# A change to a kernel

A Trainium2 kernel in raw Bass. Each change is traced through the code before it is run; then its result is given, and at the end why.

## The kernel

This version passes the check below. Parts that the changes do not touch are left out, as marked.

~~~python
from contextlib import ExitStack
import concourse.bass as bass
from concourse import mybir
F32 = mybir.dt.float32
BF16 = mybir.dt.bfloat16
I32 = mybir.dt.int32
ALU = mybir.AluOpType
ACT = mybir.ActivationFunctionType
AX = mybir.AxisListType.X
P = 128
EPS = 1e-5
NEG = -1e30
BAD_ROW = 1 << 20
class Chain:
    def __init__(self, eng, sem):
        self.eng, self.sem, self.n = eng, sem, 0
    def after(self, ins):
        ins.then_inc(self.sem, 1)
        self.n += 1
    def sync(self):
        self.eng.wait_ge(self.sem, self.n)
    def link(self, ins):
        self.after(ins)
        self.sync()
    def restart(self):
        self.sync()
        self.eng.sem_clear(self.sem)
        self.n = 0
def build(nc, d, out, sorted0, sorted1, ydram):
    B, S, C = d["L0_attn_x"].shape
    E = d["L0_ffn_router_w"].shape[0]
    F = d["L1_ffn_w1"].shape[2]
    NK = d["L0_attn_Wk"].shape[0]
    LAT = d["L1_attn_wgq"].shape[1]
    H, LH, HD, W, NL = 16, 8, 8, 32, 64
    T = S // P
    NT = B * T
    FC = F // P
    ROW = C + 2
    NT0 = sorted0.shape[0] // P
    NT1 = sorted1.shape[0] // P
    NT1U = NT1 - 1
    NB = S // W
    G = 4
# ... lines 45 to 49 left out
    y_v = ydram.rearrange("(k n p) c -> p k n c", p=P, k=2)
    ctx = ExitStack()
    with ctx:
        def sb(name, shape, dt=F32):
            return ctx.enter_context(nc.sbuf_tensor(name, shape, dt))
        def sem(name):
            return ctx.enter_context(nc.semaphore(name))
        x_all = sb("x_all", [P, NT, C])
        xr_all = sb("xr_all", [P, NT, ROW])
        xnT_all = sb("xnT_all", [C, B * (W + S)])
        w2 = sb("w2", [P, E * FC, C])
        b1T = sb("b1T", [P, E * FC])
        b2_bc = sb("b2_bc", [P, E, C])
# ... lines 63 to 66 left out
        ident = sb("ident", [P, P])
# ... lines 68 to 114 left out
        gate = sb("gate", [P, 2, NT])
# ... lines 116 to 125 left out
        expert = sb("expert", [P, 2, NT1], I32)
# ... lines 127 to 132 left out
        SPACE = 20620
        arena = sb("arena", [P, SPACE + E * F])
        w1 = arena[:, SPACE:SPACE + E * F].rearrange("p (e f) -> p e f", e=E)
        at, limit = [0], [SPACE]
        def start_views(n=0):
            at[0] = n
        def view(n, parts=P, dt=F32):
            a = arena[0:parts, at[0]:at[0] + n]
            at[0] += n
            assert at[0] <= limit[0], at[0]
            return a if dt == F32 else a.bitcast(dt)
        psum = ctx.enter_context(nc.psum_tensor("psum", [P, 8, 512], F32))
# ... lines 145 to 151 left out
        s_chain = sem("s_chain")
# ... lines 153 to 158 left out
        s_phase = sem("s_phase")
# ... lines 160 to 166 left out
        s_rt = sem("s_rt")
        s_rex = sem("s_rex")
        s_rps = sem("s_rps")
        s_slot = sem("s_slot")
        s_sc = sem("s_sc")
# ... lines 172 to 177 stand in the diff
            eng.drain().then_inc(s_phase, 1)
            eng.wait_ge(s_phase, 3 * n)
        def xnT(b, lo=0, hi=S):
            return xnT_all[:, b * (W + S) + W + lo:b * (W + S) + W + hi]
# ... lines 182 to 190 left out
        def load_list(eng, sem_, pairs):
            for dst, src in pairs:
                eng.dma_start(dst, src).then_inc(sem_, 16)
        def x_loads(sp):
            for b in range(B):
                sp.dma_start(x_all[:, b * T:(b + 1) * T, :], x_v[:, b * T:(b + 1) * T, :]).then_inc(s_x[b], 16)
# ... lines 197 to 214 left out
        def late_loads(sp):
            def prefill(dst, sem_):
                v = dst.rearrange("(n p) c -> p n c", p=P)
                sp.dma_start(v, pre_row.unsqueeze(1).to_broadcast([P, dst.shape[0] // P, ROW])).then_inc(sem_, 16)
# ... lines 219 to 389 left out
        def norm_dve(v, layer):
            def statistics(i):
                ch = Chain(v, s_chain)
                tiles = [i * 2 * T + t for t in range(2 * T)]
                if layer:
                    for t, n in enumerate(tiles):
                        if t % T == 0:
                            v.wait_ge(s_yl[t // T], 16 * (i + 1))
                        xt = flat(x_all, n)
# ... lines 399 to 415 left out
                v.tensor_scalar(rs, rs, 1.0 / C, EPS, ALU.mult, ALU.add).then_inc(s_stat, 1)
                ch.restart()
            def rows(i):
                ch = Chain(v, s_chain)
                m, rs = (a[:, i * 2 * T:(i + 1) * 2 * T] for a in (mean, rstd))
                v.wait_ge(s_root, NP2 * layer + i + 1)
# ... lines 422 to 424 left out
                for b in (2 * i, 2 * i + 1):
                    for t in range(T):
                        n = b * T + t
                        ins = v.tensor_scalar(xr_all[:, n, 0:C], flat(x_all, n), rstd[:, n:n + 1], mean[:, n:n + 1],
                                              ALU.mult, ALU.add)
                    ins.then_inc(s_xn, 1)
# ... lines 431 to 440 left out
            v.wait_ge(s_lg, B * (layer + 1))
# ... lines 442 to 447 left out
        def norm_pe(pe, layer):
            def stage(pe, prev, cur):
# ... lines 450 to 458 left out
                if prev:
                    b = batch(prev)
                    pe.wait_ge(s_xT, b + (B * layer + 1))
# ... lines 462 to 466 left out
        def norm_act(act, layer):
            def root(i):
                rs = rstd[:, i * 2 * T:(i + 1) * 2 * T]
                act.wait_ge(s_stat, i + (NP2 * layer + 1))
                act.activation(rs, rs, ACT.Sqrt).then_inc(s_root, 1)
            def channels(i):
                for b in (2 * i, 2 * i + 1):
                    act.wait_ge(s_tp, B * layer + b + 1)
                    act.activation(xnT(b), psum[:, b % 2, :], ACT.Copy).then_inc(s_xT, 1)
            root(0)
            root(1)
# ... lines 478 to 486 stand in the diff
            ch = Chain(v, s_chain)
            nt = NT1 if layer else NT0
            v.wait_ge(s_lgu, layer + 1)
            ch.link(v.tensor_reduce(top[:, :], lg[:, :, :], AX, ALU.max))
            ch.after(v.tensor_tensor(ra[:, :, :], lg[:, :, :], bc_e(top[:, :]), ALU.subtract))
            ch.sync()
            v.engine_nop().then_inc(s_rt, 1)
# ... lines 494 to 509 left out
            v.engine_nop().then_inc(s_rt, 1)
            v.wait_ge(s_rex, layer + 1)
# ... lines 512 to 517 left out
            v.wait_ge(s_rps, layer + 1)
# ... lines 519 to 522 left out
            step = 1
# ... lines 524 to 531 left out
            v.engine_nop().then_inc(s_rt, 1)
# ... lines 533 to 538 left out
            step = 1
# ... lines 540 to 559 left out
        def routing_act(act, layer):
            act.wait_ge(s_rt, 3 * layer + 1)
            act.activation(ex[:, :, :], ra[:, :, :], ACT.Exp).then_inc(s_rex, 1)
        def routing_pe(pe, layer):
            pe.wait_ge(s_rt, 3 * layer + 2)
            m = mb[:, :, :].rearrange("p t e -> p (t e)")
            pe.matmul(psum[:, 6, 0:NT * E], lower[:, :], m, start=True, stop=True)
            pe.matmul(psum[:, 7, 0:NT * E], onesb[:, 0:P], m, start=True, stop=True).then_inc(s_rps, 1)
        def scatter_pool(g, layer, choice, dst):
# ... lines 569 to 574 stand in the diff
                elif t < 2 * B:
                    g.wait_ge(a_zqr, 2 + t // 2)
                g.indirect_dma_start(out=dst, out_offset=bass.IndirectOffsetOnAxis(ap=slot[:, choice, t:t + 1], axis=0),
                                     in_=xr_all[:, t, :], in_offset=None, bounds_check=dst.shape[0] - 1,
                                     oob_is_err=False).then_inc(s_sc, 16)
# ... lines 580 to 621 left out
        (g_xTp, g_xTr, g_yp, g_yr) = (sem(n) for n in "g_xTp g_xTr g_yp g_yr".split())
# ... lines 623 to 635 left out
        def group_load(sp, g):
# ... lines 637 to 643 left out
            for j in range(4):
                e = sp.value_load(expert[0:1, 0, 4 * g + j:4 * g + j + 1], min_val=0, max_val=E - 1)
                sp.dma_start(g_w[g % 2][:, j, :, :].rearrange("p a c -> p (a c)"),
                             mix0_e[:, bass.ds(e, 1), :, :].rearrange("p o a c -> p (o a c)")).then_inc(
# ... lines 648 to 690 left out
        def group_pool(g, n):
# ... lines 692 to 697 left out
            for j in range(4):
                g.indirect_dma_start(out=ydram, out_offset=bass.IndirectOffsetOnAxis(
                    ap=g_id[r][:, j:j + 1], axis=0), in_=g_y[r][:, j, :], in_offset=None,
                    bounds_check=ydram.shape[0] - 1, oob_is_err=False).then_inc(g_sc[r], 16)
# ... lines 702 to 826 left out
        def state_act(act, three, two, one, mid, behind):
# ... lines 828 to 832 left out
            if three:
                b, r = batch(three), three[0] % 2
                act.wait_ge(b_rl, b + 1)
                for t in range(T):
                    ins = act.activation(a_on[:, t, :], a_o[r][:, t, :], ACT.Identity, bias=a_nb[:, t:t + 1],
                                         scale=a_rl[:, t:t + 1])
# ... lines 839 to 847 left out
            if one:
                b, r = batch(one), one[0] % 2
                act.wait_ge(b_g, b + 1)
                act.activation(a_G.rearrange("p k c -> p (k c)"), psum[:, 0, 0:2 * NG],
                               ACT.Copy).then_inc(b_gs, 1)
# ... lines 853 to 857 left out
        def state_dve(v, three, two, one, mid, behind):
            ch = Chain(v, s_chain)
            if three:
                v.wait_ge(b_sq, batch(three) + 1)
                ch.link(v.reciprocal(a_rl[:, :], a_ve[:, :]))
                v.scalar_tensor_tensor(out=a_nb[:, :], in0=mv4[:, :, 0], scalar=-1.0, in1=a_rl[:, :], op0=ALU.mult,
                                       op1=ALU.mult).then_inc(b_rl, 1)
# ... lines 865 to 869 left out
            if two:
# ... lines 871 to 879 left out
                v.tensor_tensor(a_bd, a_s[:, 0, :], bmask[:, :, :].rearrange("p h e -> p (h e)"),
                                ALU.mult).then_inc(b_bd, 1)
# ... lines 882 to 884 left out
            if one:
                b, r = batch(one), one[0] % 2
                v.scalar_tensor_tensor(out=a_kh[r].rearrange("p t k (h e) -> p (t k h) e", e=HD),
                                       in0=a_uk[:, bass.ds(b * 2 * S, 2 * S)].rearrange("p (n e) -> p n e", e=HD),
                                       scalar=1.0, in1=a_kn[:, :].unsqueeze(2).to_broadcast([P, NKN, HD]),
                                       op0=ALU.add, op1=ALU.mult).then_inc(b_kh, 1)
# ... lines 891 to 913 left out
        def state_pool(g, three, two, one, mid, behind):
            if three:
# ... lines 916 to 918 left out
                xb = x_all[:, bass.ds(b * T, T), :]
                g.tensor_tensor(xb, xb, a_w.rearrange("p (t c) -> p t c", t=T), ALU.add).then_inc(b_xu, 1)
# ... lines 921 to 923 left out
        def states(eng, stage):
# ... lines 925 to 928 left out
            for k in range(B + 2):
                mid, behind = None, None
                if k > FIRST and nxt <= NGR:
                    mid, nxt = nxt, nxt + 1
                if (k - FIRST) % 2 == (1 if k > FIRST else 0) and k >= FIRST and nxt < NGR:
# ... lines 934 to 1062 stand in the diff
            for b in range(B):
                if b >= 2:
                    sp.wait_ge(s_yu, b - 1)
                sp.dma_start(yl[b % 2], y_v[:, 0, b * T:(b + 1) * T, :]).then_inc(s_yl[b % 2], 16)
        start_views()
        W2 = 2 * W
        XP = W + S
        HE = G * (HD + 1)
        c_kz = [view(G * XP).rearrange("p (h n) -> p h n", h=G) for _ in range(2)]
        c_gq = [view(S) for _ in range(2)]
# ... lines 1073 to 1085 stand in the diff
        c_t = [view(T * 2 * H).rearrange("p (a n) -> p a n", a=2) for _ in range(2)]
        c_mx = view(H)
        c_lmx = view(LH)
        c_rs = view(2 * H)
        c_lrs = view(2 * LH)
        c_v = [view((NB + 1) * G * HE).rearrange("p (n g h e) -> p n g h e", n=NB + 1, g=G, h=G) for _ in range(2)]
        c_q = [mix0[:, k * S:(k + 1) * S] for k in range(2)]
# ... lines 1093 to 1095 left out
        first = ["Q", "K", "V", "G", "GX", "GQ"]
        even = ["L0", "L1", "T0", "T1", "-remT", "LT0", "LT1", "-remo", "O0", "+Q", "+K"]
        odd = ["L2", "L3", "T2", "T3", "-cbT", "LT2", "LT3", "O1", "-out", "+V", "+G", "+GX", "+GQ"]
        def ring_uses():
            seq = [(n, 0) for n in first]
            for b in range(B):
                for n in even + odd:
                    owner = b + (n[0] == "+") - (n[0] == "-")
                    if 0 <= owner < B:
# ... lines 1105 to 1110 stand in the diff
        (c_init, c_xpr, c_sr, c_sxr, c_pr, c_lpr, c_cbr) = (
            sem(n) for n in "c_init c_xpr c_sr c_sxr c_pr c_lpr c_cbr".split())
        def slot_of(name, b):
            k = uses_of[name, b]
            return psum[:, 4 + k % 4, :], r_rdy[k % 4], r_free[k % 4], k // 4 + 1
        def filled(eng, name, b):
            o, rdy, free, n = slot_of(name, b)
            eng.wait_ge(rdy, n)
            return o, free
        def emptied(eng, name, b):
            _, _, free, n = slot_of(name, b)
            eng.wait_ge(free, n)
        def attn1_init(g):
            ch = Chain(g, s_pool)
            g.sem_clear(s_pool)
            g.wait_ge(s_phase, 3)
            for r in range(2):
                g.wait_ge(g_sc[r], 64 * (NGR // 2))
            step = S // NL
            for r in range(2):
# ... lines 1131 to 1141 left out
                ch.link(g.memset(c_v[r], 0.0))
                for h in range(G):
                    ch.link(g.memset(c_v[r][W * h:W * h + W, :, :, h, HD:HD + 1], 1.0))
# ... lines 1145 to 1151 stand in the diff
                    pe.wait_ge(free, n - 1)
                return o, rdy
            def project(name, b):
# ... lines 1155 to 1182 left out
            def scores(u):
# ... lines 1184 to 1249 left out
            def remote(name, b):
# ... lines 1251 to 1263 left out
                elif name == "cbT":
                    pe.wait_ge(c_cbr, b + 1)
                    o, rdy = begin(name, b)
                    for t in range(T):
                        mm = pe.transpose(o[:, t * P:(t + 1) * P], c_cb[:, t * C:(t + 1) * C], ident[:, :])
                else:
                    emptied(pe, "cbT", b)
                    o, rdy = begin(name, b)
                    for t in range(T):
# ... lines 1273 to 1286 stand in the diff
                transposes(b, 1)
                remote("remT", b - 1)
                scores(2 * b + 1)
                latent_transposes(b, 0)
                latent_transposes(b, 1)
                remote("remo", b - 1)
# ... lines 1293 to 1299 left out
                scores(2 * b + 2)
                remote("cbT", b - 1)
                latent_transposes(b, 2)
                latent_transposes(b, 3)
                values(b, 1)
# ... lines 1305 to 1313 stand in the diff
                    act.activation(c_q[b % 2], o, ACT.Copy).then_inc(free, 1)
            def keys(b):
                if b < B:
                    o, free = filled(act, "K", b)
                    for h in range(G):
                        ins = act.activation(c_kz[b % 2][:, h, W:XP], o, ACT.Copy, scale=head_m[:, h:h + 1])
                    ins.then_inc(free, 1)
            def window_values(b):
                if b < B:
                    o, free = filled(act, "V", b)
                    for h in range(G):
                        row = slice(W * h, W * h + W)
                        ins = act.activation(c_v[b % 2][row, 1:NB + 1, :, h, 0:HD],
                                             o[row, :].rearrange("p (n g e) -> p n g e", n=NB, g=G), ACT.Copy)
                    ins.then_inc(free, 1)
            def gates(b):
                if b < B:
                    o, free = filled(act, "G", b)
                    act.activation(c_t[b % 2].rearrange("p a n -> p (a n)"), o[:, 0:T * 2 * H], ACT.Tanh,
                                   scale=0.5).then_inc(free, 1)
            def pooled_rows(b):
                if b < B:
                    act.wait_ge(c_xpr, 2 * b + 1)
                    act.activation(c_xp8.rearrange("p (n h) -> p n h", h=LH),
                                   c_xp.unsqueeze(2).to_broadcast([C, NL, LH]), ACT.Copy).then_inc(c_xpr, 1)
            def latent_queries(b):
                if b < B:
                    o, free = filled(act, "GQ", b)
                    act.activation(c_gq[b % 2][0:LAT, :], o[0:LAT, :], ACT.Copy).then_inc(free, 1)
            def probs(b, t):
                if b >= B:
                    return
                j = b * T + t
                act.wait_ge(c_sxr, j + 1)
                if j >= 2:
                    filled(act, f"T{(t - 2) % T}", b - (t < 2))
                act.activation(c_p[t % 2], c_sx[t % 2], ACT.Exp).then_inc(c_pr, 1)
            def latent_probs(b, t):
                emptied(act, f"L{t}", b)
                n = (t + 1) * P
                act.activation(c_lp[t % 2][:, 0:n], c_lsx[t % 2][:, 0:n], ACT.Exp).then_inc(c_lpr, 1)
            def latent_turned(b, t):
                o, free = filled(act, f"LT{t}", b)
                n = (t + 1) * P
                act.activation(c_lpT[t % 2][:, 0:n], o[:, 0:n], ACT.Copy).then_inc(free, 1)
            def remote(name, b):
                if b >= 0:
# ... lines 1361 to 1376 stand in the diff
                latent_turned(b, 0)
                latent_turned(b, 1)
                probs(b, 2)
                probs(b, 3)
                queries(b + 1)
                keys(b + 1)
                pooled_rows(b + 1)
                latent_probs(b, 2)
                latent_probs(b, 3)
                remote("cbT", b - 1)
                latent_turned(b, 2)
                latent_turned(b, 3)
                probs(b + 1, 0)
                probs(b + 1, 1)
# ... lines 1391 to 1399 stand in the diff
                    v.tensor_reduce(c_xp, xnT(b).rearrange("p (n e) -> p n e", n=NL), AX, ALU.add).then_inc(c_xpr, 1)
            def latent_operands(b):
                if b < B:
                    o, free = filled(v, "GX", b)
                    v.tensor_tensor(c_gk[b % 2][0:LAT, :, :],
                                    o[0:LAT, G * LAT:G * LAT + NL].unsqueeze(2).to_broadcast([LAT, NL, LH]),
                                    gk_m[:, 0:LH].unsqueeze(1).to_broadcast([LAT, NL, LH]), ALU.mult)
                    v.tensor_tensor(c_gv[b % 2][:, :, :, 0:HD],
                                    o[:, 0:G * LAT].rearrange("p (j h e) -> p j h e", j=G, h=LH),
                                    gm[:, :].unsqueeze(1).unsqueeze(3).to_broadcast([P, G, LH, HD]),
                                    ALU.mult).then_inc(free, 1)
            def window_softmax(u):
                if u >= 2 * B:
                    return
                v.wait_ge(c_sr, u + 1)
                for tt in range(2):
                    j = 2 * u + tt
                    sv = psum[:, 0:G, tt * 256:(tt + 1) * 256].rearrange("p g (h c m) -> p g h c m", h=G, c=2)
                    cur = sv[:, :, :, 1, :]
                    ch.link(v.copy_predicated(cur, later[:, :].bitcast(I32).unsqueeze(1).unsqueeze(1)
                                              .to_broadcast([P, G, G, W]), sv[:, :, :, 0, :]))
                    mx = c_mx.rearrange("p (g h) -> p g h", g=G)
                    ch.link(v.tensor_reduce(mx, cur, AX, ALU.max))
                    if j >= 2:
                        v.wait_ge(c_pr, j - 1)
                    v.tensor_tensor(c_sx[tt].rearrange("p (g h m) -> p g h m", g=G, h=G), cur,
                                    mx.unsqueeze(3).to_broadcast([P, G, G, W]), ALU.subtract).then_inc(c_sxr, 1)
                    v.wait_ge(c_sxr, j + 1)
            def latent_softmax(b, t):
                o, free = filled(v, f"L{t}", b)
                n = (t + 1) * 16
                sv = o[:, 0:n * LH].rearrange("p (n h) -> p n h", h=LH)
# ... lines 1432 to 1435 left out
                v.tensor_tensor(c_lsx[t % 2][:, 0:n * LH].rearrange("p (n h) -> p n h", h=LH), sv,
                                c_lmx.unsqueeze(1).to_broadcast([P, n, LH]), ALU.subtract).then_inc(free, 1)
                v.wait_ge(free, slot_of(f"L{t}", b)[3])
            def split(b, t):
                o, free = filled(v, f"T{t}", b)
                ov = o.rearrange("p (g q) -> p g q", g=G)
                for part, m in ((c_pp, m_prev), (c_pc, m_cur)):
                    ins = v.tensor_tensor(part[t % 2].rearrange("p (g q) -> p g q", g=G), ov,
                                          m[:, :, :].rearrange("p k q -> p (k q)").unsqueeze(1).to_broadcast([P, G, P]),
                                          ALU.mult)
                ins.then_inc(free, 1)
            def normalise(b, s):
                o, free = filled(v, f"O{s}", b)
# ... lines 1449 to 1458 left out
                v.tensor_tensor(c_rem[:, 2 * s * LAT:2 * (s + 1) * LAT].rearrange("p (n e) -> p n e", e=HD),
                                lv[:, :, 0:HD], c_lrs.unsqueeze(2).to_broadcast([P, 2 * LH, HD]),
                                ALU.mult).then_inc(free, 1)
                v.wait_ge(free, slot_of(f"O{s}", b)[3])
            def joined(b):
                if b < 0:
                    return
                o, free = filled(v, "remo", b)
                v.scalar_tensor_tensor(out=c_cb.rearrange("p (n e) -> p n e", e=HD),
                                       in0=c_t[b % 2][:, 1, :].unsqueeze(2).to_broadcast([P, T * H, HD]), scalar=1.0,
                                       in1=o.rearrange("p (n e) -> p n e", e=HD), op0=ALU.add,
                                       op1=ALU.mult).then_inc(free, 1)
                v.wait_ge(free, slot_of("remo", b)[3])
                v.tensor_tensor(c_cb, c_cb, c_lg, ALU.add).then_inc(c_cbr, 1)
            def onto_stream(b):
# ... lines 1474 to 1486 stand in the diff
                split(b, 1)
                joined(b - 1)
                window_softmax(2 * b + 1)
                normalise(b, 0)
                pooled(b + 1)
                latent_softmax(b, 2)
                latent_softmax(b, 3)
                split(b, 2)
                split(b, 3)
                window_softmax(2 * b + 2)
# ... lines 1497 to 1559 stand in the diff
            x_loads(sp)
            late_loads(sp)
            group_loads(sp)
            sp.wait_ge(s_phase, 3)
            sp.wait_ge(b_xu, 1 + B)
            y0_loads(sp)
            sp.dma_start(w1, d["L1_ffn_w1"].rearrange("e h f -> h e f")).then_inc(s_w3, 16)
            sp.wait_ge(s_phase, 9)
# ... lines 1568 to 1572 left out
        def _(g):
# ... lines 1574 to 1577 left out
            attn1_init(g)
            scatter_pool(g, 1, 0, sorted1)
# ... lines 1580 to 1585 stand in the diff
            norm_act(act, 0)
            routing_act(act, 0)
# ... lines 1588 to 1590 left out
            phase_end(act, 1)
            norm_act(act, 1)
# ... lines 1593 to 1602 stand in the diff
                         (a_nsu, 2), (a_nsq, 1), (a_red, 1), (b_w, 1), (b_xu, 1), (g_yr, 1)]:
                v.sem_inc(s, n)
            norm_dve(v, 0)
            routing_dve(v, 0)
# ... lines 1607 to 1610 left out
            phase_end(v, 1)
            v.wait_ge(s_sc, 16 * NT)
            v.wait_ge(b_xu, 1 + B)
# ... lines 1614 to 1624 stand in the diff
            pe.wait_ge(s_seta, 1)
            norm_pe(pe, 0)
# ... lines 1627 to 1630 left out
            routing_pe(pe, 0)
# ... lines 1632 to 1636 left out
            phase_end(pe, 1)
            pe.wait_ge(s_stat, NP2 + 1)
            unused_products(pe, 28)
            norm_pe(pe, 1)
            phase_end(pe, 2)
# ... lines 1642 to 1651 stand in the diff
        "L1_attn_wgk", "L1_attn_wgv", "L1_attn_r_out_w", "L1_attn_gate_local_w", "L1_attn_gate_remote_w",
        "L1_attn_w_out", "L1_ffn_gate_w", "L1_ffn_w1", "L1_ffn_b1", "L1_ffn_w2", "L1_ffn_b2"]
def kernel(**inputs):
# ... lines 1655 to 1663 left out
    shape = inputs["L0_attn_x"].shape
# ... lines 1665 to 1668 left out
    sorted1 = nc.dram_tensor("sorted1", (2 * rows + experts * P, shape[2] + 2), F32, kind="Internal").ap()
    ydram = nc.dram_tensor("ydram", (2 * rows, shape[2]), F32, kind="Internal").ap()
# ... lines 1671 to 1673 left out
~~~

## The check

Each version is built for the chip and then run in the instruction-level simulator with its race detector on. The run must end, and the outputs must be finite and agree with the reference within bounds. A version can fail by a data race, a semaphore race, a deadlock, NaN or inf, wrong values, a read of memory that it has not written, or a refusal by the build. The simulator fills memory that was never written with NaN and refuses most reads of bytes that still belong to an earlier tile.

## Change 1, to the kernel above

~~~diff
--- before.py
+++ after.py
@@ -172,6 +172,7 @@
         s_out = sem("s_out")
         s_alone = sem("s_alone")
         s_l1 = sem("s_l1")
+        s_ids = sem("s_ids")
         def alone(eng):
             eng.sem_inc(s_alone, 1)
         def phase_end(eng, n):
@@ -478,9 +479,9 @@
             if not layer:
                 setup_act(act)
             for i in range(NP2):
+                channels(i)
                 if i + 2 < NP2:
                     root(i + 2)
-                channels(i)
         def bc_e(a):
             return a.unsqueeze(2).to_broadcast([P, NT, E])
         def routing_dve(v, layer):
@@ -569,6 +570,9 @@
             g.wait_ge(s_slot, layer + 1)
             g.wait_ge(s_xn, B * (layer + 1))
             g.wait_ge(s_pre[layer], 16)
+            if layer and not choice:
+                g.tensor_copy(xr_all[:, :, C:C + 1], gate[:, 0, :].unsqueeze(2)).then_inc(s_ids, 1)
+                g.wait_ge(s_ids, 1)
             for t in range(NT):
                 if layer:
                     g.wait_ge(c_sxr, (choice * NT + t) // 3 + 1)
@@ -934,129 +938,6 @@
                     behind, nxt = nxt, nxt + 1
                 stage(eng, one_of(k - 2), one_of(k - 1), one_of(k), mid, behind)
             assert nxt == NGR + 1
-        start_views()
-        RING = 8
-        FX = 4
-        f_xb = [view(FX * ROW).rearrange("p (j c) -> p j c", j=FX) for _ in range(RING // FX)]
-        f_x = [f_xb[r // FX][:, r % FX, :] for r in range(RING)]
-        f_y = [view(C) for _ in range(RING)]
-        f_xT = [view(P) for _ in range(2)]
-        f_w1 = [view(F) for _ in range(4)]
-        f_hT = [view(F) for _ in range(4)]
-        f_id = [sb(f"f_id{r}", [P, 1], I32) for r in range(RING)]
-        f_xTp, f_xTr, f_hp, f_hTr, f_yp, f_yr, f_idr = (
-            sem(n) for n in "f_xTp f_xTr f_hp f_hTr f_yp f_yr f_idr".split())
-        f_ld = [sem(f"f_ld{h}") for h in range(RING // FX)]
-        f_sc = [sem(f"f_sc{r}") for r in range(RING)]
-        f_w = [sem(f"f_w{r}") for r in range(4)]
-        def steps(lead, lag, step):
-            for k in range(-lead, NT1 + lag):
-                step(k)
-        def tile(k, off):
-            n = k + off
-            return (n, n // RING, n % RING) if 0 <= n < NT1U else None
-        def rows_here(eng, rr, u):
-            eng.wait_ge(f_ld[rr // FX], (u + 1) * 16)
-        def expert_of(eng, k):
-            return eng.value_load(expert[0:1, 1, bass.ds(k, 1)], min_val=0, max_val=E - 1)
-        def ffn_sp(sp):
-            sv = sorted1.rearrange("(n p) c -> p n c", p=P)
-            def step(k):
-                t = tile(k, -2)
-                if t:
-                    n, u, rr = t
-                    e = expert_of(sp, n)
-                    if n >= 4:
-                        sp.wait_ge(f_hp, n - 3)
-                    sp.dma_start(f_w1[rr % 4], w1[:, bass.ds(e, 1), :].rearrange("p a f -> p (a f)")).then_inc(
-                        f_w[rr % 4], 16)
-                if k % FX == 0 and k < NT1:
-                    h = k // FX % 2
-                    if k >= RING:
-                        sp.wait_ge(f_xTp, k - FX)
-                        sp.wait_ge(f_idr, k - FX)
-                    sp.dma_start(f_xb[h], sv[:, k:k + FX, :]).then_inc(f_ld[h], 16)
-            steps(0, 2, step)
-        def ffn_pe(pe):
-            def step(k):
-                t = tile(k, 1)
-                if t:
-                    n, u, rr = t
-                    rows_here(pe, rr, u)
-                    pe.transpose(psum[:, rr % 2, 0:P], f_x[rr][:, 0:C], ident[:, :]).then_inc(f_xTp, 1)
-                t = tile(k, 0)
-                if t:
-                    n, u, rr = t
-                    pe.wait_ge(f_xTr, n + 1)
-                    pe.wait_ge(f_w[rr % 4], (u * 2 + (rr // 4 + 1)) * 16)
-                    for j in range(FC):
-                        mm = pe.matmul(psum[:, 2 + rr % 2, j * P:(j + 1) * P], f_w1[rr % 4][:, j * P:(j + 1) * P],
-                                       f_xT[rr % 2], start=True, stop=True)
-                    mm.then_inc(f_hp, 1)
-                t = tile(k, -2)
-                if t:
-                    n, u, rr = t
-                    e = expert_of(pe, n)
-                    pe.wait_ge(f_hTr, n + 1)
-                    if n >= 2:
-                        pe.wait_ge(f_yr, n - 1)
-                    for j in range(FC):
-                        mm = pe.matmul(psum[:, 6 + rr % 2, 0:C], f_hT[rr % 4][:, j * P:(j + 1) * P],
-                                       w2[:, bass.ds(e * FC + j, 1), :].rearrange("p a f -> p (a f)"),
-                                       start=(j == 0), stop=(j == FC - 1))
-                    mm.then_inc(f_yp, 1)
-            steps(1, 2, step)
-        def ffn_act(act):
-            def step(k):
-                t = tile(k, 1)
-                if t:
-                    n, u, rr = t
-                    act.wait_ge(f_xTp, n + 1)
-                    act.activation(f_xT[rr % 2], psum[:, rr % 2, 0:P], ACT.Copy).then_inc(f_xTr, 1)
-                t = tile(k, 0)
-                if t:
-                    n, u, rr = t
-                    e = expert_of(act, n)
-                    act.wait_ge(f_hp, n + 1)
-                    for j in range(FC):
-                        ins = act.activation(f_hT[rr % 4][:, j * P:(j + 1) * P],
-                                             psum[:, 2 + rr % 2, j * P:(j + 1) * P], ACT.Relu,
-                                             bias=b1T[:, bass.ds(e * FC + j, 1)])
-                    ins.then_inc(f_hTr, 1)
-            steps(1, 0, step)
-        def ffn_dve(v):
-            def step(k):
-                t = tile(k, 1)
-                if t:
-                    n, u, rr = t
-                    rows_here(v, rr, u)
-                    if u:
-                        v.wait_ge(f_sc[rr], u * 16)
-                    v.tensor_copy(f_id[rr][:, :], f_x[rr][:, C + 1:C + 2].bitcast(I32)).then_inc(f_idr, 1)
-                t = tile(k, -2)
-                if t:
-                    n, u, rr = t
-                    e = expert_of(v, n)
-                    v.wait_ge(f_yp, n + 1)
-                    if u:
-                        v.wait_ge(f_sc[rr], u * 16)
-                    v.tensor_tensor(f_y[rr], psum[:, 6 + rr % 2, 0:C],
-                                    b2_bc[:, bass.ds(e, 1), :].rearrange("p a f -> p (a f)"),
-                                    ALU.add).then_inc(f_yr, 1)
-            steps(1, 2, step)
-        def ffn_pool(g):
-            def step(k):
-                t = tile(k, 0)
-                if t:
-                    n, u, rr = t
-                    g.wait_ge(f_idr, n + 1)
-                    alone(g)
-                    g.wait_ge(f_yr, n + 1)
-                    alone(g)
-                    g.indirect_dma_start(out=ydram, out_offset=bass.IndirectOffsetOnAxis(
-                        ap=f_id[rr][:, :], axis=0), in_=f_y[rr], in_offset=None,
-                        bounds_check=ydram.shape[0] - 1, oob_is_err=False).then_inc(f_sc[rr], 16)
-            steps(0, 0, step)
         def y0_loads(sp):
             for r in range(2):
                 sp.wait_ge(g_sc[r], 64 * (NGR // 2))
@@ -1073,13 +954,15 @@
         c_gk = [view(LH * NL).rearrange("p (n h) -> p n h", h=LH) for _ in range(2)]
         c_gv = [view(G * LH * (HD + 1)).rearrange("p (j h e) -> p j h e", j=G, h=LH) for _ in range(2)]
         c_lg = view(S)
+        c_p = [view(512) for _ in range(2)]
+        between = at[0]
         c_lsx = [view(512) for _ in range(2)]
         c_sx = [view(512) for _ in range(2)]
-        c_p = [view(512) for _ in range(2)]
         c_pp = [view(512) for _ in range(2)]
         c_pc = [view(512) for _ in range(2)]
         c_lp = [view(512) for _ in range(2)]
         c_lpT = [view(512) for _ in range(2)]
+        between_end = at[0]
         c_rem = view(T * LAT)
         c_rT = view(T * LAT)
         c_xp = view(NL)
@@ -1105,6 +988,8 @@
                         seq.append((n.lstrip("+-"), owner))
             seq += [(n, B - 1) for n in ("remT", "remo", "cbT", "out")]
             return {use: k for k, use in enumerate(seq)}
+        M1 = 5
+        z_add = [sem(f"z_add{b}") for b in range(B)]
         uses_of = ring_uses()
         r_rdy = [sem(f"r_rdy{n}") for n in range(4)]
         r_free = [sem(f"r_free{n}") for n in range(4)]
@@ -1145,7 +1030,7 @@
                 ch.link(g.tensor_copy(c_gv[r][:, :, :, HD:HD + 1],
                                       gm[:, :].unsqueeze(1).unsqueeze(3).to_broadcast([P, G, LH, 1])))
             g.engine_nop().then_inc(c_init, 1)
-        def attn1_pe(pe):
+        def attn1_pe(pe, lo, hi):
             def begin(name, b):
                 o, rdy, free, n = slot_of(name, b)
                 if n > 1:
@@ -1273,14 +1158,15 @@
                         mm = pe.matmul(o[:, t * C:(t + 1) * C], c_cbT[:, t * P:(t + 1) * P], wout[:, :], start=True,
                                        stop=True)
                 mm.then_inc(rdy, 1)
-            for name in first:
-                project(name, 0)
-            emptied(pe, "V", 0)
-            emptied(pe, "G", 0)
-            routing_pe(pe, 1)
-            scores(0)
-            pe.wait_ge(s_rt, 6)
-            for b in range(B):
+            if lo == 0:
+                for name in first:
+                    project(name, 0)
+                emptied(pe, "V", 0)
+                emptied(pe, "G", 0)
+                routing_pe(pe, 1)
+                scores(0)
+                pe.wait_ge(s_rt, 6)
+            for b in range(lo, hi):
                 latent_scores(b, 0)
                 latent_scores(b, 1)
                 transposes(b, 0)
@@ -1305,9 +1191,10 @@
                 remote("out", b - 1)
                 for name in ("V", "G", "GX", "GQ"):
                     project(name, b + 1)
-            for name in ("remT", "remo", "cbT", "out"):
-                remote(name, B - 1)
-        def attn1_act(act):
+            if hi == B:
+                for name in ("remT", "remo", "cbT", "out"):
+                    remote(name, B - 1)
+        def attn1_act(act, lo, hi):
             def queries(b):
                 if b < B:
                     o, free = filled(act, "Q", b)
@@ -1361,16 +1248,17 @@
                     o, free = filled(act, name, b)
                     dst = c_rT if name == "remT" else c_cbT
                     act.activation(dst, o[:, 0:T * LAT if name == "remT" else S], ACT.Copy).then_inc(free, 1)
-            queries(0)
-            keys(0)
-            window_values(0)
-            pooled_rows(0)
-            routing_act(act, 1)
-            gates(0)
-            latent_queries(0)
-            probs(0, 0)
-            probs(0, 1)
-            for b in range(B):
+            if lo == 0:
+                queries(0)
+                keys(0)
+                window_values(0)
+                pooled_rows(0)
+                routing_act(act, 1)
+                gates(0)
+                latent_queries(0)
+                probs(0, 0)
+                probs(0, 1)
+            for b in range(lo, hi):
                 latent_probs(b, 0)
                 latent_probs(b, 1)
                 remote("remT", b - 1)
@@ -1391,9 +1279,10 @@
                 window_values(b + 1)
                 gates(b + 1)
                 latent_queries(b + 1)
-            remote("remT", B - 1)
-            remote("cbT", B - 1)
-        def attn1_dve(v):
+            if hi == B:
+                remote("remT", B - 1)
+                remote("cbT", B - 1)
+        def attn1_dve(v, lo, hi):
             ch = Chain(v, s_chain)
             def pooled(b):
                 if b < B:
@@ -1474,13 +1363,16 @@
                 if b < 0:
                     return
                 o, free = filled(v, "out", b)
+                if b >= M1:
+                    v.wait_ge(z_add[b], 32)
                 xb = x_all[:, b * T:(b + 1) * T, :]
                 v.tensor_tensor(xb, xb, o.rearrange("p (t c) -> p t c", t=T), ALU.add).then_inc(free, 1)
-            pooled(0)
-            routing_dve(v, 1)
-            latent_operands(0)
-            window_softmax(0)
-            for b in range(B):
+            if lo == 0:
+                pooled(0)
+                routing_dve(v, 1)
+                latent_operands(0)
+                window_softmax(0)
+            for b in range(lo, hi):
                 latent_softmax(b, 0)
                 latent_softmax(b, 1)
                 split(b, 0)
@@ -1497,63 +1389,163 @@
                 normalise(b, 1)
                 onto_stream(b - 1)
                 latent_operands(b + 1)
-            joined(B - 1)
-            onto_stream(B - 1)
+            if hi == B:
+                joined(B - 1)
+                onto_stream(B - 1)
             ch.restart()
-        s_ids = sem("s_ids")
+        start_views(between)
+        RING = 8
+        FX = 4
+        f_xb = [view(FX * ROW).rearrange("p (j c) -> p j c", j=FX) for _ in range(RING // FX)]
+        f_x = [f_xb[r // FX][:, r % FX, :] for r in range(RING)]
+        f_y = [view(C) for _ in range(RING)]
+        f_xT = [view(P) for _ in range(2)]
+        f_w1 = [view(F) for _ in range(4)]
+        f_hT = [view(F) for _ in range(3)]
+        assert at[0] <= between_end
+        f_id = [sb(f"f_id{r}", [P, 2], I32) for r in range(RING)]
+        f_xTp, f_xTr, f_hp, f_hTr, f_yp, f_yr, f_idr, f_yb = (
+            sem(n) for n in "f_xTp f_xTr f_hp f_hTr f_yp f_yr f_idr f_yb".split())
+        f_ld = [sem(f"f_ld{h}") for h in range(RING // FX)]
+        f_sc = [sem(f"f_sc{r}") for r in range(RING)]
+        f_w = [sem(f"f_w{r}") for r in range(4)]
+        def steps(lead, lag, step):
+            for k in range(-lead, NT1 + lag):
+                step(k)
+        def tile(k, off):
+            n = k + off
+            return (n, n // RING, n % RING) if 0 <= n < NT1U else None
+        def rows_here(eng, rr, u):
+            eng.wait_ge(f_ld[rr // FX], (u + 1) * 16)
+        def expert_of(eng, k):
+            return eng.value_load(expert[0:1, 1, bass.ds(k, 1)], min_val=0, max_val=E - 1)
+        def ffn_sp(sp):
+            sv = sorted1.rearrange("(n p) c -> p n c", p=P)
+            def step(k):
+                t = tile(k, -2)
+                if t:
+                    n, u, rr = t
+                    e = expert_of(sp, n)
+                    if n >= 4:
+                        sp.wait_ge(f_hp, n - 3)
+                    sp.dma_start(f_w1[rr % 4], w1[:, bass.ds(e, 1), :].rearrange("p a f -> p (a f)")).then_inc(
+                        f_w[rr % 4], 16)
+                if k % FX == 0 and k < NT1:
+                    h = k // FX % 2
+                    if k >= RING:
+                        sp.wait_ge(f_xTp, k - FX)
+                        sp.wait_ge(f_idr, k - FX)
+                    sp.dma_start(f_xb[h], sv[:, k:k + FX, :]).then_inc(f_ld[h], 16)
+            steps(0, 2, step)
+        def ffn_pe(pe):
+            def step(k):
+                t = tile(k, 1)
+                if t:
+                    n, u, rr = t
+                    rows_here(pe, rr, u)
+                    pe.transpose(psum[:, rr % 2, 0:P], f_x[rr][:, 0:C], ident[:, :]).then_inc(f_xTp, 1)
+                t = tile(k, 0)
+                if t:
+                    n, u, rr = t
+                    pe.wait_ge(f_xTr, n + 1)
+                    pe.wait_ge(f_w[rr % 4], (u * 2 + (rr // 4 + 1)) * 16)
+                    for j in range(FC):
+                        mm = pe.matmul(psum[:, 2 + rr % 2, j * P:(j + 1) * P], f_w1[rr % 4][:, j * P:(j + 1) * P],
+                                       f_xT[rr % 2], start=True, stop=True)
+                    mm.then_inc(f_hp, 1)
+                t = tile(k, -2)
+                if t:
+                    n, u, rr = t
+                    e = expert_of(pe, n)
+                    pe.wait_ge(f_hTr, n + 1)
+                    if n >= 2:
+                        pe.wait_ge(f_yr, n - 1)
+                    for j in range(FC):
+                        mm = pe.matmul(psum[:, 6 + rr % 2, 0:C], f_hT[n % 3][:, j * P:(j + 1) * P],
+                                       w2[:, bass.ds(e * FC + j, 1), :].rearrange("p a f -> p (a f)"),
+                                       start=(j == 0), stop=(j == FC - 1))
+                    mm.then_inc(f_yp, 1)
+            steps(1, 2, step)
+        def ffn_act(act):
+            def step(k):
+                t = tile(k, 1)
+                if t:
+                    n, u, rr = t
+                    act.wait_ge(f_xTp, n + 1)
+                    act.activation(f_xT[rr % 2], psum[:, rr % 2, 0:P], ACT.Copy).then_inc(f_xTr, 1)
+                t = tile(k, 0)
+                if t:
+                    n, u, rr = t
+                    e = expert_of(act, n)
+                    act.wait_ge(f_hp, n + 1)
+                    for j in range(FC):
+                        ins = act.activation(f_hT[n % 3][:, j * P:(j + 1) * P],
+                                             psum[:, 2 + rr % 2, j * P:(j + 1) * P], ACT.Relu,
+                                             bias=b1T[:, bass.ds(e * FC + j, 1)])
+                    ins.then_inc(f_hTr, 1)
+            steps(1, 0, step)
+        def ffn_dve(v):
+            def step(k):
+                t = tile(k, 1)
+                if t:
+                    n, u, rr = t
+                    rows_here(v, rr, u)
+                    if u:
+                        v.wait_ge(f_sc[rr], u * 16)
+                    v.tensor_copy(f_id[rr][:, :], f_x[rr][:, C:C + 2].bitcast(I32)).then_inc(f_idr, 1)
+                t = tile(k, -2)
+                if t:
+                    n, u, rr = t
+                    e = expert_of(v, n)
+                    v.wait_ge(f_yp, n + 1)
+                    if u:
+                        v.wait_ge(f_sc[rr], u * 16)
+                    v.tensor_tensor(f_y[rr], psum[:, 6 + rr % 2, 0:C],
+                                    b2_bc[:, bass.ds(e, 1), :].rearrange("p a f -> p (a f)"),
+                                    ALU.add).then_inc(f_yb, 1)
+                    v.wait_ge(f_yb, n + 1)
+                    v.tensor_scalar(f_y[rr], f_y[rr], f_id[rr][:, 0:1].bitcast(F32), None,
+                                    ALU.mult).then_inc(f_yr, 1)
+            steps(1, 2, step)
+        def ffn_pool(g):
+            def step(k):
+                t = tile(k, 0)
+                if t:
+                    n, u, rr = t
+                    g.wait_ge(f_idr, n + 1)
+                    alone(g)
+                    g.wait_ge(f_yr, n + 1)
+                    alone(g)
+                    g.indirect_dma_start(out=ydram, out_offset=bass.IndirectOffsetOnAxis(
+                        ap=f_id[rr][:, 1:2], axis=0), in_=f_y[rr], in_offset=None,
+                        bounds_check=ydram.shape[0] - 1, oob_is_err=False).then_inc(f_sc[rr], 16)
+            steps(0, 0, step)
         def ids1(g):
             g.wait_ge(s_sc, 16 * NT * 2)
             g.iota(xr_all[:, :, C + 1:C + 2].bitcast(I32), pattern=[[P, NT], [0, 1]], base=NT * P,
                    channel_multiplier=1).then_inc(s_ids, 1)
-            g.wait_ge(s_ids, 1)
-        start_views()
-        Z = 4
-        z_y = [view(2 * S).rearrange("p (k t c) -> p k t c", k=2, t=T) for _ in range(Z)]
-        z_ld = [sem(f"z_ld{r}") for r in range(Z)]
-        z_s = sem("z_s")
-        z_x = sem("z_x")
+            g.tensor_copy(xr_all[:, :, C:C + 1], gate[:, 1, :].unsqueeze(2)).then_inc(s_ids, 1)
+            g.wait_ge(s_ids, 3)
+        def last_pool(g):
+            for r in range(RING):
+                g.wait_ge(f_sc[r], 16 * ((NT1U - r - 1) // RING + 1))
+            for b in list(range(M1, B)) + list(range(M1)):
+                if b == M1 - 1:
+                    filled_free = slot_of("out", b)
+                    g.wait_ge(filled_free[2], filled_free[3])
+                for k in range(2):
+                    if k:
+                        g.wait_ge(z_add[b], 16)
+                    g.dma_start(x_all[:, b * T:(b + 1) * T, :], y_v[:, k, b * T:(b + 1) * T, :],
+                                accum_op=ALU.add).then_inc(z_add[b], 16)
         def last_sp(sp):
-            sp.wait_ge(s_phase, 9)
-            for r in range(RING):
-                sp.wait_ge(f_sc[r], 16 * ((NT1U - r - 1) // RING + 1))
-            def load(b):
-                for k in range(2):
-                    sp.dma_start(z_y[b % Z][:, k, :, :], y_v[:, k, b * T:(b + 1) * T, :]).then_inc(z_ld[b % Z], 16)
-            for b in range(Z):
-                load(b)
-            for b in range(B):
-                sp.wait_ge(z_x, b + 1)
-                if b + Z < B:
-                    load(b + Z)
+            for b in list(range(M1)) + list(range(M1, B)):
+                sp.wait_ge(z_add[b], 32)
+                if b >= M1:
+                    _, _, free, n = slot_of("out", b)
+                    sp.wait_ge(free, n)
                 sp.dma_start(out_v[:, b * T:(b + 1) * T, :], x_all[:, b * T:(b + 1) * T, :]).then_inc(s_out, 16)
             sp.wait_ge(s_out, 16 * B)
-        def last_act(act):
-            with act.Fori(0, B // Z) as i:
-                for r in range(Z):
-                    b = i * Z + r
-                    act.wait_ge(z_ld[r], (i + 1) * 32)
-                    for t in range(T):
-                        ins = act.activation(z_y[r][:, 0, t, :], z_y[r][:, 0, t, :], ACT.Copy,
-                                             scale=gate[:, 0, bass.ds(b * T + t, 1)])
-                    ins.then_inc(z_s, 1)
-        def last_dve(v):
-            ch = Chain(v, s_chain)
-            with v.Fori(0, B // Z) as i:
-                for r in range(Z):
-                    b = i * Z + r
-                    v.wait_ge(z_ld[r], (i + 1) * 32)
-                    for t in range(T):
-                        n = b * T + t
-                        xt = x_all[:, bass.ds(n, 1), :].rearrange("p a c -> p (a c)")
-                        ch.after(v.scalar_tensor_tensor(out=xt, in0=z_y[r][:, 1, t, :],
-                                                        scalar=gate[:, 1, bass.ds(n, 1)], in1=xt,
-                                                        op0=ALU.mult, op1=ALU.add))
-                    v.wait_ge(z_s, b + 1)
-                    alone(v)
-                    ch.sync()
-                    xb = x_all[:, bass.ds(b * T, T), :]
-                    v.tensor_tensor(xb, xb, z_y[r][:, 0, :, :], ALU.add).then_inc(z_x, 1)
-                    ch.restart()
         block = ctx.enter_context(nc.Block())
         @block.sync
         def _(sp):
@@ -1580,6 +1572,7 @@
             ids1(g)
             scatter_pool(g, 1, 1, sorted1)
             ffn_pool(g)
+            last_pool(g)
         @block.scalar
         def _(act):
             setup_loads(act)
@@ -1593,10 +1586,11 @@
             phase_end(act, 2)
             act.wait_ge(c_init, 1)
             act.wait_ge(s_l1, 1)
-            attn1_act(act)
+            attn1_act(act, 0, M1)
             phase_end(act, 3)
             ffn_act(act)
-            last_act(act)
+            phase_end(act, 4)
+            attn1_act(act, M1, B)
         @block.vector
         def _(v):
             for s, n in [(a_uqr, 2), (a_zqr, 2), (a_ukr, 2),
@@ -1614,11 +1608,12 @@
             norm_dve(v, 1)
             phase_end(v, 2)
             v.wait_ge(c_init, 1)
-            attn1_dve(v)
+            attn1_dve(v, 0, M1)
             phase_end(v, 3)
             v.wait_ge(s_w3, 48)
             ffn_dve(v)
-            last_dve(v)
+            phase_end(v, 4)
+            attn1_dve(v, M1, B)
         @block.tensor
         def _(pe):
             setup_pe(pe)
@@ -1642,10 +1637,12 @@
             pe.wait_ge(c_init, 1)
             pe.wait_ge(s_l1, 1)
             pe.wait_ge(s_lgu, 2)
-            attn1_pe(pe)
+            attn1_pe(pe, 0, M1)
             phase_end(pe, 3)
             pe.wait_ge(s_w3, 48)
             ffn_pe(pe)
+            phase_end(pe, 4)
+            attn1_pe(pe, M1, B)
 _INS = ["L0_attn_x", "L0_attn_Wq", "L0_attn_bq", "L0_attn_Wk", "L0_attn_bk", "L0_attn_Wv", "L0_attn_bv",
         "L0_attn_Wo", "L0_attn_bo", "L0_attn_ln_g", "L0_attn_ln_b", "L0_ffn_router_w", "L0_ffn_router_b",
         "L0_ffn_expert_w", "L0_ffn_expert_b", "L1_attn_wq", "L1_attn_wk", "L1_attn_wv", "L1_attn_wgq",
~~~

### Trace

1. The diff, hunk by hunk.
- `s_ids` is declared earlier. `norm_act` swaps `channels(i)` and `root(i + 2)`.
- `scatter_pool` copies `gate[:, 0, :]` into column C of `xr_all`, with `s_ids`.
- The FFN definitions move behind attention. `c_p` moves before `between`; six view pairs lie between `between` and `between_end`.
- `M1 = 5` and `z_add[b]` are new. `attn1_pe/act/dve` take `lo, hi`, and `onto_stream` waits on `z_add` for b >= 5.
- The FFN views restart at `between`, `f_hT` has 3 slots, `f_id` has two columns, and `f_yb` is new.
- `ids1` also copies the second gate. `last_pool` accumulates ydram into `x_all`; `last_sp` stores; `last_act` and `last_dve` go.
- Blocks: attention 0..5, phase 3, FFN, phase 4, attention 5..B.

2. Sizes. `psum` banks hold 512 and `xnT(b)` fills one, so S=512 and T=4. Transposes against `ident` give C=128 and ROW=130. B is a multiple of 4 by `Fori(0, B // Z)`; B=8 is taken, so NT=32. F is not printed.

3. Does the `norm_act` swap make a cycle? `channels(0)` waits for `s_tp` of batches 0 and 1. Those need `rows(0)`, which needs `s_root` 1, and `root(0)` and `root(1)` precede the loop. `root(2)` is needed only by `rows(2)`. The DVE order is in left-out lines 431 to 440; nothing printed makes batch 0 depend on `root(2)`.

4. Gate columns. The pool copy follows waits on `s_slot` >= 2 and `s_xn` >= 2B. Layer-0 scatters read column C, but DVE waits `s_sc, 16 * NT` before its layer-1 norm, so `s_xn` carries that order. The first copy brings `s_ids` to 1; `ids1` waits `s_sc` 1024 and brings it to 3 by two increments, then waits 3. The gate's writer lies in left-out routing lines, so its order before `s_slot` cannot be read here.

5. Does scatter pacing block? The last wait is (32+31)//3+1 = 22 on `c_sxr`. Part one runs `window_softmax` for u=0..10, so j=0..21 gives exactly 22 increments. Pool can therefore finish its scatters without part two.

6. What crosses the split? At the end of b=4, `probs(5, 0)` and `probs(5, 1)` have written `c_p`, which lies below `between`. `window_softmax(10)` consumed the scores of banks 0 to 3. V, G, GX and GQ of batch 5 are consumed by ACT and DVE in iteration 4. `c_rem` and `c_v` lie past `between_end`; `c_q` is in `mix0`. `s_chain` is cleared by `ch.restart()`, so the second `Chain` starting at 0 matches. FFN use of banks 0 to 3, 6 and 7 starts after phase 3 and ends before phase 4 on PE, ACT and DVE.

7. Is the FFN region large enough? The six pairs are 12 * 512 = 6144 words. FFN takes 2*4*130 = 1040, `f_y` 1024, `f_xT` 256 and 7F. With F=512 that is 5904 words, and the assert holds. The `f_id` growth is 32 bytes over eight tensors.

8. `f_hT[n % 3]`: ACT writes tile 3 into slot 0 after `f_hp` >= 4. PE issues the tile-0 product at k=2, and the tile-3 hidden matmuls at k=3. The Trainium skill's tensor engine page says matmuls complete in program order, so `f_hp` = 4 implies that slot 0 was read. This holds for n=4 and for later tiles.

9. Scaling on DVE: tile 0 does the bias add, increments `f_yb` to 1, waits 1, then multiplies `f_y[0]` by `f_id[0][:, 0:1]`. The id copy was issued at k=-1 and the multiply at k=2; the wait on `f_yb` covers a later DVE instruction, and the DVE queue is FIFO. The scalar is a [P, 1] SBUF operand, legal.

10. Final adds. Pool waits every `f_sc[r]`, then issues accumulating DMAs for b=5, 6, 7, 0, 1, 2, 3, 4. The second waits 16 of `z_add[b]`, so the two accumulates are serial. DVE `onto_stream(5)` waits 32. For 0..3 the stream update came before phase 3. For 4 pool waits the "out" slot's free count, met in DVE iteration 5, which needs no `z_add`. No cycle. `last_sp` waits `z_add` 32 and, for b >= 5, the free count. Accumulation from GpSimd is allowed.

11. Now the removed ordering: who stops part two from overwriting the FFN views? `phase_end` is `eng.drain().then_inc(s_phase, 1)` and a wait for `3 * n`, called by ACT, DVE and PE only. Drains there cover their own instructions. `f_xb` and `f_w1` DMAs were waited for by their consumers. `f_y` has another reader: pool's `indirect_dma_start(... in_=f_y[rr] ...).then_inc(f_sc[rr], 16)`.

12. Who waits for those reads? `ffn_dve` waits `f_sc[rr], u * 16` before reuse, which covers use u-1 only. The final use of each of eight slots is waited for only in `last_pool`. With NT1U=71, say, tiles 63..70 are those scatters. The one for tile 70 is issued after `f_yr` = 71, while DVE, having issued its last multiply, proceeds to drain and phase 4. ACT and PE wait for DVE's phase count, not pool's.

13. Do addresses overlap? Relative to `between`: `f_y` occupies words 1040..2063. `c_lsx` is 0..1023, `c_sx[0]` 1024..1535, `c_sx[1]` 1536..2047, `c_pp[0]` 2048..2559. So `c_sx[0]` covers `f_y[0]` to most of `f_y[3]`, `c_sx[1]` covers most of the rest, and `c_pp[0]` covers the last 16 words of `f_y[7]`.

14. Part two, b=5 on DVE: `latent_softmax(5, 0)` and `(5, 1)` touch only `c_lsx`; `split(5, 0)` writes `c_pp[0]`; `window_softmax(11)` writes `c_sx`. The waits on that path for other engines' work are `filled` on ring slots, `c_sr`, `c_pr` and `c_lpr`, set by PE and ACT, neither of which waits on `f_sc` or `z_add`. The first `z_add` wait is `if b >= M1` in `onto_stream(5)`, reached in iteration 6. So DMA reads of `f_y` and these writes are unordered. `alone(g)` increments `s_alone`, and no printed line waits on it there. The old version had `last_sp` wait `f_sc` for every slot before reusing its arena; the new phase 4 has no counterpart.

15. Weighing. Deadlock, space and step-10 suspicions closed. The fault is the write-after-read hazard between the last `f_y` scatters on pool and DVE's `split(5, 0)` and `window_softmax(11)`. It exists on every schedule as a missing order, though a late write may leave values intact. Forecast: a data race on the arena, reported at the start of attention's second part.

Verdict before the run: it fails with a data race (chance of passing: 14 in 100).

### Result

The version failed with a data race.

~~~text
RaceCondition: Single-core race (core 0)
WRITE(arena) without proper synchronization with prior op READ(arena) that updates f_sc7 to 128, but this WRITE only waited on f_sc7 >= 112. The prior op is SDMA packets on SWDGE queue 0 (qPoolDynamic) engines 0,1,2,3,4,5,6,7,8,9,10,11,12,13,14,15 (#199 on engine 0).
Prior Instruction I-3352 :  PL DMACopy out=[dt.float32@ydram_set:[[128, 8192], [1, 128]]] in=[dt.float32@arena_set+10448:[[24716, 128], [1, 128]], dt.int32@f_id7_set+1:[[2, 128], [1, 1]], R[Pool_val_8191_3350]] queue=qPoolDynamic mode=Copy oob_is_err=False cce_op=AluOpType.bypass single_packet=False ant_dge_precooked=False  update:S[f_sc7]+=16
Current Instruction I-10158 : DVE TensorTensor wait:S[r_rdy0]>=32 out=[dt.float32@arena_set+10560:[[24716, 128], [1, 512]]] in=[dt.float32@psum_set+2048:[[4096, 128], [1, 512]], dt.float32@m_prev_set:[[128, 128], [0, 4], [1, 128]]] op=AluOpType.mult 
~~~

## Trying a fix

Steps 11 to 14 found this fault. The read at `arena` word 10448 is `f_y[7]`; the write at 10560 is `c_pp[0]`, in `split(5, 0)`. The 16 words 10560..10575 are shared. DVE's last `f_sc` wait on slot 7 is 112; its eighth scatter brings 128.

~~~diff
--- before.py
+++ after.py
@@ -1613,4 +1613,6 @@
             v.wait_ge(s_w3, 48)
             ffn_dve(v)
+            for r in range(RING):
+                v.wait_ge(f_sc[r], 16 * ((NT1U - r - 1) // RING + 1))
             phase_end(v, 4)
             attn1_dve(v, M1, B)
~~~

DVE now waits for the last scatter of all eight `f_y` slots, 128 for slot 7, before phase 4, so its own writes and, through the phase, those of ACT and PE come after the reads. Pool needs only `f_yr` and 22 counts of `c_sxr`, all given earlier, so no cycle appears. No space is added. The remaining risk lies in part two and the accumulating DMAs, which the race kept from being checked to the end. Chance of passing: 77 in 100.

The patched version passed the check.

The run confirms the missing order; it was not made on a chip. The patch cures the fault but orders more than needed: ACT, DVE and PE all wait at phase 4, though DVE's first write onto `f_y` is `split(5, 0)`. That gives up overlap of the last scatters with the start of part two. "Pool needs only `f_yr` and 22 counts of `c_sxr`" is false: `ffn_pool` also waits `f_idr`.

## Why change 1 failed

A compute engine may write over a buffer that a DMA reads once it is ordered after the DMA's full completion count, while a smaller count does not tell which bytes are done, as the DMA page of the Trainium skill has it; a drain on ACT, DVE and PE says nothing of Pool's transfers. Before the change, `last_sp` waited for every `f_sc` before its loads reused the arena, and ACT and DVE followed through `z_ld`. On a chip a late scatter could send attention words to `ydram`; not run.

The trace in hindsight. The trace's forecast was right, and steps 11 to 14 decided it.

The message settles the guesses of step 2: 8192 rows of `ydram` are twice 4096, so B is 8 with S 512. The count of 128 fits step 12's assumed NT1U of 71, and the addresses match step 13. Steps 3 and 4 rested partly on left-out lines; the run of the patched version shows no fault there. Step 15 named no second fault, and none appeared.

To carry over. When a change lets a later phase reuse memory that outgoing DMAs read, check that each new writer on a compute engine whose bytes overlap theirs is ordered after the final full count of their semaphores, by its own wait or through another engine that waited, since a drain-and-barrier among compute engines does not cover another queue's transfers.
